# A change to a kernel

A Trainium2 kernel in raw Bass. Each change is traced through the code before it is run; then its result is given, and at the end why.

## The inputs

The reference program's inputs, by name, type and shape:

~~~text
x: float32 [16, 56, 256]
ctx_1024: float32 [16, 1500, 128]
mask_BxS2_bf1: bool [16, 1500]
L0_xattn_Wq: float32 [256, 2048]
L0_xattn_Wk: float32 [128, 1024]
L0_xattn_Wv: float32 [128, 1024]
L0_xattn_Wo: float32 [2048, 256]
L0_ffn_factors: float32 [8, 256, 256]
L0_ffn_bias: float32 [256]
L1_xattn_Wq: float32 [256, 2048]
L1_xattn_Wk: float32 [128, 2048]
L1_xattn_Wv: float32 [128, 2048]
L1_xattn_Wo: float32 [2048, 256]
L1_xattn_gq: float32 [128]
L1_xattn_gk: float32 [128]
L1_ffn_w_router: float32 [256, 16]
L1_ffn_we1: float32 [16, 256, 128]
L1_ffn_we3: float32 [16, 256, 128]
L1_ffn_we2: float32 [16, 128, 256]
L1_ffn_ws1: float32 [256, 512]
L1_ffn_ws3: float32 [256, 512]
L1_ffn_ws2: float32 [512, 256]
~~~

## The kernel

This version passes the check below. Parts that the changes do not touch are left out, as marked.

~~~python
import collections
import itertools
from collections import namedtuple
from contextlib import ExitStack
import concourse.bass as bass
from concourse import mybir
F32 = mybir.dt.float32
F32R = mybir.dt.float32r
BF16 = mybir.dt.bfloat16
U8 = mybir.dt.uint8
ALU = mybir.AluOpType
ACT = mybir.ActivationFunctionType
AX = mybir.AxisListType
B, QS, D = 16, 56, 256
S, C = 1500, 128
H, HD, G0 = 16, 128, 8
KT, NT = 125, 12
QW, HALF = H * QS, H * QS // 2
TT, NTT = 112, 8
KC = D // 128
RANK, E, HS = 8, 16, 512
NEXP = E + HS // 128
TOPK = 4
LN_EPS = 1e-5
RMS_EPS = 1e-5
MASKED = 32768.0
# ... lines 27 to 37 stand in the diff
    def add(kind, b):
        JOBS.append(Job(kind, b, made[kind, b]))
        made[kind, b] += 1
        return len(JOBS) - 1
    for b in range(B):
        for t in range(NT):
# ... lines 44 to 50 stand in the diff
    return COUNTS[kinds][n]
def job_at(kind, b, i):
    return JOBS.index(Job(kind, b, i))
def first_of(b, kind):
    return job_at(kind, b, 0)
def last_of(b, kinds):
    return max(n for t in range(NT) for n in STEP_JOBS.get((b, t), []) if JOBS[n].kind in kinds)
ORDER = [("S", 0, 0), ("S", 0, 1), ("S", 1, 0), ("S", 1, 1), ("D", 0, 0), ("D", 0, 1), ("-", 0, 0)]
ORDER += [("S", t, half) for t in range(2, NT) for half in range(2)]
assert len(ORDER) % 3 == 0
def need(eng, sem, value):
    if isinstance(value, int) and value <= 0:
        return
    eng.wait_ge(sem, value)
def layer_norm_vector(dve, m, s):
# ... lines 66 to 73 left out
    dve.reciprocal(m.rstd[:, :], m.std[:, :]).then_inc(s.ln_rstd, 1)
    dve.wait_ge(s.ln_rstd, 1)
    for j in range(NTT):
        dve.tensor_scalar(m.xn[:, j, :], m.x[:, j, :], m.meanvar[:, j, 0:1], m.rstd[:, j:j + 1],
                          ALU.subtract, ALU.mult).then_inc(s.xn, 1)
# ... lines 79 to 86 left out
PRE = [("fold", 0, i) for i in range(8)] + [("gram", 0, g) for g in range(NG)] + [("valid", 0, 0), ("turn", 0, 0), ("turn", 0, 1)]
# ... lines 88 to 96 left out
    kind, half, i = job
# ... lines 98 to 100 left out
def before_attention(nc, m, a, tag, sem):
# ... lines 102 to 104 left out
    with ExitStack() as ctx:
        sb = lambda n, sh, dt: ctx.enter_context(nc.sbuf_tensor(f"{tag}_{n}", sh, dt))
# ... lines 107 to 109 left out
        wkT0 = m.land[:, 0:G0 * C].rearrange("p (g c) -> p g c", c=C)
        nat = m.spare[0:KT, 0:NT * C].rearrange("p (t c) -> p t c", c=C)
        xn = m.xq[0:TT, :, :].rearrange("p (j a) c -> p j (a c)", a=2)
        wkT1 = sb("wkT1", [HD, H, C], F32)
        fold_hi, fold_lo = sb("fold_hi", [128, H, KC, C], F32R), sb("fold_lo", [128, H, KC, C], F32R)
# ... lines 115 to 117 left out
        msum = sb("msum", [KT, B], F32)
        masku = sb("masku", [KT, B, NT], U8)
        maskf = sb("maskf", [KT, B, NT], F32)
# ... lines 121 to 123 left out
        half_of = lambda half: slice(HALF * half, HALF * half + HALF)
        pair = lambda buf, i: buf[:, 2 * i:2 * i + 2, :, :].rearrange("p h k c -> p (h k c)")
        q_rows = lambda half, h: m.qs[:, 8 * half:8 * half + 8, h, :]
        q_first = m.qs[:, 0, :, :].rearrange("p h q -> p (h q)")
# ... lines 128 to 148 left out
        def _(act):
            def root(half):
                four = slice(4 * half, 4 * half + 4)
                act.wait_ge(s.ln_var, half + 1)
                act.activation(std[:, four], vareps[:, four], ACT.Sqrt).then_inc(s.ln_std, 1)
            for job in PRE_RING:
# ... lines 155 to 160 left out
                if job == ("q", 0, 6):
                    act.wait_ge(s.ld_land, 16)
                    act.activation(m.chi0[:, :], m.land[:, :], ACT.Copy).then_inc(s.ctx_hi, 1)
                if job == ("q", 1, 0):
                    act.wait_ge(s.on_act, copied(("q", 0, 14)))
                    act.wait_ge(s.on_dve, copied(("q", 0, 15)))
                    act.activation(m.qhi0[:, :], q_first, ACT.Copy).then_inc(s.q_hi, 1)
                if job == ("q", 1, 5):
                    act.wait_ge(s.ld_nat, 16)
                    act.wait_ge(s.ready, PRE_RING.index(("turn", 1, 1)) + 1)
                    act.activation(m.xq[:, :, :].bitcast(F32R), nat[:, :, :], ACT.Copy).then_inc(s.nat_hi, 1)
                if kind == "fold":
                    act.wait_ge(s.ready, n)
                    act.activation(pair(fold_hi, i), bank[:, :], ACT.Copy, scale=SCALE).then_inc(s.f_hi, 1)
                elif kind == "gram":
                    act.wait_ge(s.ready, n)
                    act.activation(m.norm_hi[:, 512 * i:512 * i + 512], bank[:, :], ACT.Copy).then_inc(s.g_hi, 1)
                elif kind == "turn":
                    act.wait_ge(s.ready, n)
                    act.activation(xhi[:, i, half_of(half)], bank[:, 0:HALF], ACT.Copy).then_inc(s.x_hi, 1)
                elif kind == "q" and copied_by(job) == "act":
                    act.wait_ge(s.ready, n)
                    act.activation(q_rows(half, i), bank[:, 0:HALF].rearrange("p (b q) -> p b q", q=QS), ACT.Copy).then_inc(s.on_act, 1)
        @block.gpsimd
        def _(pool):
            for i in range(NLOW):
                pool.wait_ge(s.ctx_hi, 1)
                cols = slice(S // NLOW * i, S // NLOW * (i + 1))
                pool.tensor_tensor(m.clo0[:, cols], m.land[:, cols], m.chi0[:, cols].bitcast(F32), ALU.subtract).then_inc(s.ctx_lo, 1)
# ... lines 190 to 192 left out
        def _(dve):
            def norm_sums(half):
# ... lines 195 to 200 left out
                four = slice(4 * half, 4 * half + 4)
                dve.wait_ge(s.ln_aggr, 4 * half + 4)
                dve.tensor_scalar(vareps[:, four], meanvar[:, four, 1], LN_EPS, None, ALU.add).then_inc(s.ln_var, 1)
            def norm_rows(half):
                four = slice(4 * half, 4 * half + 4)
                dve.wait_ge(s.ln_std, half + 1)
                dve.reciprocal(rstd[:, four], std[:, four]).then_inc(s.ln_rstd, 1)
                dve.wait_ge(s.ln_rstd, half + 1)
                for j in range(4 * half, 4 * half + 4):
                    if j >= 6:
                        dve.wait_ge(s.ready, PRE_RING.index(("turn", 0, 1)) + 1)
                    dve.tensor_scalar(xn[:, j % 6, :], m.x[:, j, :], meanvar[:, j, 0:1], rstd[:, j:j + 1],
                                      ALU.subtract, ALU.mult).then_inc(s.xn, 1)
            def side_job(job):
# ... lines 215 to 217 left out
                if kind == "M":
                    t, cols = i // 2, half_of(i % 2)
                    bias = m.mask_bias[:, 0, t:t + 1]
                    if t == 0:
                        dve.wait_ge(s.const, 4)
                        dve.tensor_scalar(m.top[:, cols], bank[0:KT, 0:HALF], bias, None, ALU.add).then_inc(s.side_dve, 1)
                    else:
                        dve.wait_ge(s.side_dve, n - 1)
                        dve.scalar_tensor_tensor(m.top[:, cols], bank[0:KT, 0:HALF], bias, m.top[:, cols], ALU.add, ALU.max).then_inc(s.side_dve, 1)
# ... lines 227 to 229 left out
            def make_shift():
                dve.wait_ge(s.side_dve, len(PRE_SIDE))
                dve.wait_ge(s.ld_const, 32)
                dve.tensor_tensor(m.shift0[:, :].rearrange("p (j c) -> p j c", c=TT),
                                  m.negmax[:, :].unsqueeze(2).to_broadcast([TT, QBLK, TT]),
                                  m.ident[0:TT, 0:TT].unsqueeze(1).to_broadcast([TT, QBLK, TT]),
                                  ALU.mult).then_inc(s.shift, 1)
            def twice_less_high():
                dve.wait_ge(s.nat_hi, 1)
                dve.scalar_tensor_tensor(m.xq[:, :, :], nat[:, :, :], 2.0, m.xq[:, :, :],
                                         ALU.mult, ALU.subtract).then_inc(s.xq, 1)
# ... lines 241 to 243 left out
            for job in PRE:
# ... lines 245 to 257 left out
                if job == ("gram", 0, 1):
                    dve.wait_ge(s.ld_mask, 16)
                    dve.tensor_scalar(m.mask_bias[:, :, :], masku[:, :, :], MASKED, -MASKED, ALU.mult, ALU.add).then_inc(s.const, 1)
# ... lines 261 to 270 left out
                if kind == "fold":
                    dve.wait_ge(s.f_hi, i + 1)
                    dve.scalar_tensor_tensor(pair(fold_lo, i), bank[:, :], SCALE, pair(fold_hi, i).bitcast(F32),
                                             ALU.mult, ALU.subtract).then_inc(s.on_dve, 1)
                elif kind == "gram":
                    dve.wait_ge(s.g_hi, i + 1)
                    cols = slice(512 * i, 512 * i + 512)
                    dve.tensor_tensor(m.norm_lo[:, cols], bank[:, :], m.norm_hi[:, cols].bitcast(F32),
                                      ALU.subtract).then_inc(s.on_dve, 1)
                elif kind == "valid":
                    dve.tensor_scalar(m.valid[:, :], bank[:, 0:B], 1.0, None, ALU.min).then_inc(s.on_dve, 1)
# ... lines 282 to 288 left out
        def _(pe):
# ... lines 290 to 306 left out
            for job in PRE:
# ... lines 308 to 327 left out
                elif kind == "valid":
                    pe.wait_ge(s.mcount, 2)
                    pe.wait_ge(s.const, 1)
                    last = pe.matmul(bank[:, 0:B], m.ones[0:KT, :], msum[:, :], start=True, stop=True)
# ... lines 332 to 340 left out
                    for kc in range(KC):
                        pe.matmul(bank[:, 0:HALF], fold_lo[:, i, kc, :], xhi[:, kc, half_of(half)], start=kc == 0, stop=False)
                        pe.matmul(bank[:, 0:HALF], fold_hi[:, i, kc, :], xlo[:, kc, half_of(half)], start=False, stop=False)
                        last = pe.matmul(bank[:, 0:HALF], fold_hi[:, i, kc, :], xhi[:, kc, half_of(half)],
                                         start=False, stop=kc == KC - 1)
                last.then_inc(s.ready, 1)
def batches(eng, body):
    for b in range(B):
        body(b, b % 2, b + 1 < B, b + 2 < B)
def tile_ahead(lag, b, t):
    if t + lag < NT:
        return [(b, t + lag)]
    return [(b + 1, t + lag - NT)] if b + 1 < B else []
# ... lines 354 to 360 stand in the diff
        sb = lambda n, sh, dt: ctx.enter_context(nc.sbuf_tensor(f"{tag}_{n}", sh, dt))
        psum = lambda n, sh: ctx.enter_context(nc.psum_tensor(f"{tag}_{n}", sh, F32))
        land = m.land
        chi = [m.chi0, sb("chi1", [C, S], F32R)]
        clo = [m.clo0, sb("clo1", [C, S], F32R)]
        nat = [m.spare[0:KT, 0:NT * C].rearrange("p (t c) -> p t c", c=C), sb("nat1", [KT, NT, C], F32)]
        xq = m.xq
        qhi = [m.qhi0, sb("qhi1", [C, QW], F32R)]
        qlo = [m.qlo0, sb("qlo1", [C, QW], F32R)]
        P = [sb(f"probs{i}", [KT, QW], F32) for i in range(NP)]
        acc = sb("acc", [KT, QW], F32)
        top, negmax = m.top, m.negmax
        shift = [m.shift0, sb("shift1", [TT, QW], F32R)]
        prod = [sb(f"prod{i}", [KT, 4, C], F32) for i in range(NPROD)]
# ... lines 375 to 381 stand in the diff
        block = ctx.enter_context(nc.Block())
        def bank_of(kind, t, half):
            return slots[:, ORDER.index((kind, t, half)) % 3, :]
        def wait_bank(pe, b, kind, t, half):
            at = ORDER.index((kind, t, half)) - 3
            while True:
                if at < 0:
                    b, at = b - 1, at + len(ORDER)
                if b < 0:
                    return
                kind, t, half = ORDER[at]
                if kind == "S" and b < B:
                    return pe.wait_ge(s.probs, 2 * (NT * b + t) + half + 1)
                if kind == "D" and b > 0:
                    return pe.wait_ge(s.den_out, 2 * b - 1 + half)
                at -= 3
        def side_done(eng, n):
            if JOBS[n].kind == "V":
                eng.wait_ge(s.side_act, number(n, "V"))
            else:
                eng.wait_ge(s.side_dve, number(n, "MTNA"))
        @block.sync
        def _(sp):
# ... lines 405 to 407 left out
            def load_nat(b):
                need(sp, s.pv, NT * (b - 1))
                need(sp, s.xq, b - 2)
                sp.dma_start(nat[b % 2][:, :, :], a.ctxN[b, :, :, :]).then_inc((s.ld_nat0, s.ld_nat1)[b % 2], 16)
            for b in range(1, B):
                load_nat(b)
                if b + 1 < B:
                    load_land(b + 1)
            sp.wait_ge(s.ctx_lo, NLOW * (B - 1))
            sp.dma_start(m.wvT[:, :, :], a.wvT0).then_inc(s.ld_wv, 16)
            sp.wait_ge(s.pv, NT * (B - 1))
            sp.wait_ge(s.side_pe, last_of(B - 2, "MTNA") + 1)
            sp.dma_start(m.vo[:, :, :], a.wo0).then_inc(s.ld_wo, 16)
        @block.scalar
        def _(act):
            def high_parts(b):
                need(act, s.ld_land, 16 * (b - 1))
                if b >= 2:
                    act.wait_ge(s.scores, 2 * NT * (b - 1))
                    act.wait_ge(s.side_pe, last_of(b - 2, "NA") + 1)
                act.activation(chi[b % 2][:, :], land[:, :], ACT.Copy).then_inc(s.ctx_hi, 1)
                act.activation(qhi[b % 2][:, :], m.qs[:, b, :, :].rearrange("p h q -> p (h q)"), ACT.Copy).then_inc(s.q_hi, 1)
            def nat_high(b):
                act.wait_ge((s.ld_nat0, s.ld_nat1)[b % 2], 16 * ((b + 1) // 2))
# ... lines 432 to 448 stand in the diff
                if t >= NP:
                    need(act, s.acc, (NT - 1) * b + max(1, t - NP))
                else:
                    need(act, s.acc, (NT - 1) * b + t + 1 - NP)
                for i in range(2):
                    act.wait_ge(s.scores, 2 * (NT * b + t) + i + 1)
                    act.activation(P[t % NP][:, HALF * i:HALF * i + HALF], bank_of("S", t, i)[0:KT, 0:HALF], ACT.Exp,
                                   bias=m.mask_bias[:, b, t:t + 1]).then_inc(s.probs, 1)
            def values_out(b):
                act.wait_ge(s.pv, NT * b + NT)
                dst = m.qs[:, b, :, :].rearrange("p (a h) q -> p a (h q)", a=2)
                act.activation(dst, psO[:, :, 0:HALF], ACT.Copy, scale=m.valid[:, b:b + 1]).then_inc(s.o_raw, 1)
# ... lines 461 to 467 stand in the diff
            for b in range(B):
                for t in range(NT):
                    if t == 1 and b > 0:
                        sums_out(b - 1)
                    if t == NT - 1 and b + 2 < B:
                        high_parts(b + 2)
                    for tile in tile_ahead(1, b, t):
                        exp(*tile)
                    for n in STEP_JOBS[b, t]:
                        if JOBS[n].kind == "A":
                            add_up(n)
                        if JOBS[n].kind == "V":
                            i = JOBS[n].i
                            act.wait_ge(s.side_pe, n + 1)
                            act.activation(m.vo[:, 2 * i:2 * i + 2, :], side[n % 3][:, :], ACT.Copy).then_inc(s.side_act, 1)
                values_out(b)
                norms_out(b)
                if b + 1 < B:
                    nat_high(b + 1)
            sums_out(B - 1)
        @block.gpsimd
        def _(pool):
            def context_low(b, i):
                pool.wait_ge(s.ctx_hi, b)
                cols = slice(S // NLOW * i, S // NLOW * (i + 1))
                pool.tensor_tensor(clo[b % 2][:, cols], land[:, cols], chi[b % 2][:, cols].bitcast(F32),
                                   ALU.subtract).then_inc(s.ctx_lo, 1)
            def query_low(b):
                pool.wait_ge(s.q_hi, b)
                if b >= 2:
                    pool.wait_ge(s.scores, 2 * NT * (b - 1))
                pool.tensor_tensor(qlo[b % 2][:, :], m.qs[:, b, :, :].rearrange("p h q -> p (h q)"),
                                   qhi[b % 2][:, :].bitcast(F32), ALU.subtract).then_inc(s.q_lo, 1)
            def add(b, t):
                pool.wait_ge(s.probs, 2 * (NT * b + t + 1))
                if t == 1:
                    need(pool, s.den, 2 * b)
                    pool.tensor_tensor(acc[:, :], P[0][:, :], P[1][:, :], ALU.add).then_inc(s.acc, 1)
                else:
                    pool.wait_ge(s.acc, (NT - 1) * b + t - 1)
                    pool.tensor_tensor(acc[:, :], acc[:, :], P[t % NP][:, :], ALU.add).then_inc(s.acc, 1)
            def halve(n):
# ... lines 510 to 532 stand in the diff
                        elif t == NLOW:
                            query_low(b + 1)
# ... lines 535 to 542 stand in the diff
                b, t, half = JOBS[n].b, JOBS[n].i // 2, JOBS[n].i % 2
                cols = slice(HALF * half, HALF * half + HALF)
                bank = side[n % 3][0:KT, 0:HALF]
                bias = m.mask_bias[:, b, t:t + 1]
                dve.wait_ge(s.side_pe, n + 1)
                if t == 0:
                    dve.tensor_scalar(top[:, cols], bank, bias, None, ALU.add).then_inc(s.side_dve, 1)
                else:
                    dve.wait_ge(s.side_dve, number(job_at("M", b, JOBS[n].i - 2), "MTNA"))
                    dve.scalar_tensor_tensor(top[:, cols], bank, bias, top[:, cols], ALU.add, ALU.max).then_inc(s.side_dve, 1)
            def turn_max(n):
                b, i = JOBS[n].b, JOBS[n].i
                dve.wait_ge(s.side_pe, n + 1)
# ... lines 556 to 558 left out
                if i == 1:
                    dve.wait_ge(s.side_dve, number(n, "MTNA"))
                    need(dve, s.scores, 2 * NT * (b - 1))
                    dve.tensor_tensor(shift[b % 2][:, :].rearrange("p (j c) -> p j c", c=TT),
                                      negmax[:, :].unsqueeze(2).to_broadcast([TT, QBLK, TT]),
                                      m.ident[0:TT, 0:TT].unsqueeze(1).to_broadcast([TT, QBLK, TT]),
                                      ALU.mult).then_inc(s.shift, 1)
            def twice_less_high(b):
                dve.wait_ge(s.nat_hi, b)
                dve.scalar_tensor_tensor(xq[:, :, :].bitcast(F32), nat[b % 2][:, :, :], 2.0, xq[:, :, :].bitcast(F32),
                                         ALU.mult, ALU.subtract).then_inc(s.xq, 1)
            def multiply(n):
                kind, b, i = JOBS[n]
                at = number(n, kind) - 1
                if n == first_of(b, "N"):
# ... lines 574 to 594 stand in the diff
                elif JOBS[n].kind == "T":
                    turn_max(n)
                elif JOBS[n].kind == "A":
                    multiply(n)
                elif JOBS[n].kind == "N":
                    multiply(n)
                    if JOBS[n].i >= LAG_N:
                        add_up(JOBS[n].b, JOBS[n].i - LAG_N)
            for b in range(B):
                for t in range(NT):
                    jobs = STEP_JOBS[b, t]
                    if t == 0 and b > 0:
                        if b + 1 < B:
# ... lines 608 to 618 stand in the diff
                if half == 0 and t == 0:
                    need(pe, s.ctx_lo, NLOW * b)
                    need(pe, s.q_lo, b)
                    need(pe, s.shift, b)
                wait_bank(pe, b, "S", t, half)
                keys = slice(KT * t, KT * t + KT)
                cols = slice(HALF * half, HALF * half + HALF)
                out = bank_of("S", t, half)[0:KT, 0:HALF]
                pe.matmul(out, clo[b % 2][:, keys], qhi[b % 2][:, cols], start=True, stop=False)
                pe.matmul(out, chi[b % 2][:, keys], qlo[b % 2][:, cols], start=False, stop=False)
                pe.matmul(out, chi[b % 2][:, keys], qhi[b % 2][:, cols], start=False, stop=False)
                pe.matmul(out, m.ones_r[:, :], shift[b % 2][:, cols], start=False, stop=True).then_inc(s.scores, 1)
            def values_half(b, t, half):
                if half == 0:
                    pe.wait_ge(s.probs, 2 * (NT * b + t + 1))
                    if t == 0:
                        need(pe, (s.ld_nat0, s.ld_nat1)[b % 2], 16 * ((b + 1) // 2))
                        need(pe, s.o_raw, b)
                cols = slice(HALF * half, HALF * half + HALF)
                last = pe.matmul(psO[:, half, 0:HALF], nat[b % 2][:, t, :], P[t % NP][:, cols], start=t == 0, stop=t == NT - 1)
                if half == 1:
                    last.then_inc(s.pv, 1)
            def sums(b):
                pe.wait_ge(s.acc, (NT - 1) * (b + 1))
                for half in range(2):
                    wait_bank(pe, b + 1, "D", 0, half)
                    pe.matmul(bank_of("D", 0, half)[:, 0:HALF], m.ones[0:KT, :], acc[:, HALF * half:HALF * half + HALF],
                              start=True, stop=True).then_inc(s.den, 1)
            def side_job(n):
                kind, b, i = JOBS[n]
# ... lines 649 to 654 left out
                        pe.wait_ge(s.ctx_hi, b)
                        pe.wait_ge(s.q_hi, b)
                    last = pe.matmul(bank[0:KT, 0:HALF], chi[b % 2][:, KT * t:KT * t + KT],
                                     qhi[b % 2][:, HALF * half:HALF * half + HALF], start=True, stop=True)
                elif kind == "T":
                    if i == 0:
                        side_done(pe, last_of(b - 1, "M"))
                    for c in range(4):
                        j = 4 * i + c
                        last = pe.transpose(bank[0:TT, KT * c:KT * c + KT], top[:, TT * j:TT * j + TT], m.ident[0:KT, 0:KT])
                elif kind == "V":
                    pe.wait_ge(s.ld_wv, 16)
                    pe.wait_ge(s.ld_wo, 16)
# ... lines 668 to 674 stand in the diff
                last.then_inc(s.side_pe, 1)
            for half in range(2):
                scores_half(0, 0, half)
            for b in range(B):
                for t in range(NT):
                    jobs = list(STEP_JOBS[b, t])
                    def side_jobs(count):
                        for n in jobs[:count]:
                            side_job(n)
                        del jobs[:count]
                    for half in range(2):
                        for tile in tile_ahead(1, b, t):
                            scores_half(*tile, half)
                        if half == 1 and t == 0 and b > 0:
                            sums(b - 1)
                        side_jobs(len(jobs) // (4 - half))
                    values_half(b, t, 0)
                    side_jobs(len(jobs) // 2)
                    values_half(b, t, 1)
                    side_jobs(len(jobs))
            sums(B - 1)
def second_attention(nc, m, a, tag, sem):
    s = semaphores(sem, tag, [
        "ld_land", "ld_nat0", "ld_nat1", "ctx_hi", "ctx_lo", "q_hi", "q_lo", "scores", "scaled", "probs", "pv", "acc",
        "den", "inv", "o_raw", "o_done", "fold_pe", "fold_act", "fold_dve", "y_pe", "y_act"])
    LAG, NP = 2, 3
    with ExitStack() as ctx:
        sb = lambda n, sh, dt: ctx.enter_context(nc.sbuf_tensor(f"{tag}_{n}", sh, dt))
        psum = lambda n, sh: ctx.enter_context(nc.psum_tensor(f"{tag}_{n}", sh, F32))
        land = m.land
        chi = [sb(f"chi{i}", [C, S], F32R) for i in range(2)]
        clo = [sb(f"clo{i}", [C, S], F32R) for i in range(2)]
        nat = [m.nat0, sb("nat1", [KT, NT, C], F32)]
        qhi = [sb(f"qhi{i}", [C, QW], F32R) for i in range(2)]
        qlo = [sb(f"qlo{i}", [C, QW], F32R) for i in range(2)]
        scaled = [sb(f"scaled{i}", [KT, QW], F32) for i in range(2)]
        P = [sb(f"probs{i}", [KT, QW], F32) for i in range(NP)]
        acc = sb("acc", [KT, QW], F32)
        inv = sb("inv", [C, 2, HALF], F32)
# ... lines 714 to 720 left out
        def _(sp):
# ... lines 722 to 724 left out
            def load_nat(b, par):
                need(sp, s.pv, NT * (b - 1))
# ... lines 727 to 735 left out
        def _(act):
            def high_parts(b, par):
                need(act, s.ld_land, 16 * b)
                need(act, s.scores, NT * (b - 1))
                act.activation(chi[par][:, :], land[:, :], ACT.Copy).then_inc(s.ctx_hi, 1)
                act.activation(qhi[par][:, :], m.qs[:, bass.ds(b, 1), :, :].rearrange("p o h q -> p (o h q)"),
                               ACT.Copy).then_inc(s.q_hi, 1)
            def exp(b, par, t):
                need(act, s.pv, NT * b + t + 1 - NP)
                if t >= NP:
                    need(act, s.acc, (NT - 1) * b + max(1, t - NP))
                else:
                    need(act, s.acc, (NT - 1) * b + t + 1 - NP)
                act.wait_ge(s.scaled, NT * b + t + 1)
                act.activation(P[t % NP][:, :], scaled[t % 2][:, :], ACT.Exp).then_inc(s.probs, 1)
            def values_out(b):
                act.wait_ge(s.pv, NT * b + NT)
                dst = m.qs[:, bass.ds(b, 1), :, :].rearrange("p o (a h) q -> p (o a) (h q)", a=2)
                act.activation(dst, psO[:, :, 0:HALF], ACT.Copy).then_inc(s.o_raw, 1)
# ... lines 755 to 763 left out
            def keep_fold(i):
                act.wait_ge(s.fold_pe, i + 1)
                act.activation(fold_rows(i), fold_bank(i), ACT.Copy).then_inc(s.fold_act, 1)
# ... lines 767 to 773 left out
            act.wait_ge(s.ctx_lo, B)
            for i in range(KC):
                act.wait_ge(s.y_pe, i + 1)
                act.activation(land[:, HALF * i:HALF * i + HALF], slots[:, 0, i, 0:HALF], ACT.Copy).then_inc(s.y_act, 1)
        @block.gpsimd
        def _(pool):
# ... lines 780 to 782 left out
            def add(b, par, t):
                pool.wait_ge(s.probs, NT * b + t + 1)
                if t == 1:
                    need(pool, s.den, b)
                    pool.tensor_tensor(acc[:, :], P[0][:, :], P[1][:, :], ALU.add).then_inc(s.acc, 1)
                else:
                    pool.wait_ge(s.acc, (NT - 1) * b + t - 1)
                    pool.tensor_tensor(acc[:, :], acc[:, :], P[t % NP][:, :], ALU.add).then_inc(s.acc, 1)
# ... lines 791 to 799 left out
        def _(dve):
            def scale_scores(b, par, t):
                dve.wait_ge(s.scores, NT * b + t + 1)
                need(dve, s.probs, NT * b + t - 1)
                src = slots[0:KT, t % 2, :, 0:HALF].rearrange("p a (h q) -> p a h q", q=QS)
                rk = m.rk[:, bass.ds(b, 1), t, :].rearrange("p o (a h) -> p (o a) h", a=2).unsqueeze(3)
                dve.tensor_tensor(scaled[t % 2][:, :].rearrange("p (a h q) -> p a h q", a=2, q=QS), src,
                                  rk.to_broadcast([KT, 2, H // 2, QS]), ALU.mult).then_inc(s.scaled, 1)
            def query_low(b, par):
                dve.wait_ge(s.q_hi, b + 1)
                dve.tensor_tensor(qlo[par][:, :], m.qs[:, bass.ds(b, 1), :, :].rearrange("p o h q -> p (o h q)"),
                                  qhi[par][:, :].bitcast(F32), ALU.subtract).then_inc(s.q_lo, 1)
            def invert(b):
                dve.wait_ge(s.den, b + 1)
                need(dve, s.o_done, 2 * b)
                for half in range(2):
                    dve.reciprocal(inv[:, half, :], norm_banks[:, half, 0:HALF]).then_inc(s.inv, 1)
            def normalise(b):
                dve.wait_ge(s.o_raw, b + 1)
                o = m.qs[:, bass.ds(b, 1), :, :].rearrange("p o (a h) q -> p (o a) (h q)", a=2)
                for half in range(2):
                    dve.wait_ge(s.inv, 2 * b + half + 1)
                    dve.tensor_tensor(o[:, half, :], inv[:, half, :], o[:, half, :], ALU.mult).then_inc(s.o_done, 1)
            def body(b, par, nxt, nxt2):
                start = isinstance(b, int) and b == 0
                for t in range(NT):
                    for bt, tt in tile_ahead(LAG, b, t):
                        scale_scores(bt, bt % 2, tt)
                    if t == 0 and not start:
                        invert(b - 1)
                    if t == 1 and not start:
                        normalise(b - 1)
# ... lines 832 to 844 left out
            invert(B - 1)
            normalise(B - 1)
        @block.tensor
        def _(pe):
            def scores_half(b, par, t, half):
# ... lines 850 to 854 left out
                keys = slice(KT * t, KT * t + KT)
                cols = slice(HALF * half, HALF * half + HALF)
                out = slots[0:KT, t % 2, half, 0:HALF]
                pe.matmul(out, clo[par][:, keys], qhi[par][:, cols], start=True, stop=False)
                pe.matmul(out, chi[par][:, keys], qlo[par][:, cols], start=False, stop=False)
                last = pe.matmul(out, chi[par][:, keys], qhi[par][:, cols], start=False, stop=True)
                if half == 1:
                    last.then_inc(s.scores, 1)
            def values_half(b, par, t, half):
                if half == 0:
                    pe.wait_ge(s.probs, NT * b + t + 1)
                    if t == 0:
                        need(pe, (s.ld_nat0, s.ld_nat1)[par], 8 * (b + par))
                        need(pe, s.o_raw, b)
# ... lines 869 to 871 left out
                cols = slice(HALF * half, HALF * half + HALF)
                last = pe.matmul(psO[:, half, 0:HALF], nat[par][:, t, :], P[t % NP][:, cols], start=t == 0, stop=t == NT - 1)
                if half == 1:
                    last.then_inc(s.pv, 1)
            def sums(b):
                pe.wait_ge(s.acc, (NT - 1) * (b + 1))
                need(pe, s.inv, 2 * b)
# ... lines 879 to 881 left out
                for half in range(2):
                    last = pe.matmul(norm_banks[:, half, 0:HALF], m.ones[0:KT, :], acc[:, HALF * half:HALF * half + HALF],
                                     start=True, stop=True)
                last.then_inc(s.den, 1)
# ... lines 886 to 902 left out
            def values_fold(i, heads):
                for h in heads:
                    last = pe.matmul(slots[:, 0, i, 0:HALF], m.vo[:, h, 128 * i:128 * i + 128], m.qs[:, 0:8, h, :], start=h == 0, stop=h == H - 1)
# ... lines 906 to 914 left out
            pe.wait_ge(s.scaled, NT * B)
            pe.wait_ge(s.o_done, B)
            values_fold(0, range(0, 4))
            sums(B - 1)
# ... lines 919 to 940 left out
def layer_norm_half_vector(dve, m, s, half):
# ... lines 942 to 947 left out
    four = slice(4 * half, 4 * half + 4)
# ... lines 949 to 951 left out
    dve.reciprocal(m.rstd[:, four], m.std[:, four]).then_inc(s.ln_rstd, 1)
    dve.wait_ge(s.ln_rstd, half + 1)
    for j in tiles:
        dve.tensor_scalar(m.xn[:, j, :], m.x[:, j, :], m.meanvar[:, j, 0:1], m.rstd[:, j:j + 1],
                          ALU.subtract, ALU.mult).then_inc(s.xn, 1)
def layer_norm_half_scalar(act, m, s, half):
    four = slice(4 * half, 4 * half + 4)
    act.wait_ge(s.ln_var, half + 1)
    act.activation(m.std[:, four], m.vareps[:, four], ACT.Sqrt).then_inc(s.ln_std, 1)
def between_layers(nc, m, a, tag, sem):
# ... lines 962 to 965 left out
    with ExitStack() as ctx:
        sb = lambda n, sh, dt: ctx.enter_context(nc.sbuf_tensor(f"{tag}_{n}", sh, dt))
# ... lines 968 to 973 left out
        wkT = sb("wkT", [HD, H, C], F32)
# ... lines 975 to 985 left out
        qs_of = lambda half, h: m.qs[:, 8 * half:8 * half + 8, h, :]
        wide = lambda bank: bank[:, 0:HALF].rearrange("p (b q) -> p b q", q=QS)
        @block.sync
        def _(sp):
            sp.dma_start(fac[:, :, :, :], a.factors).then_inc(s.ld_fac, 16)
            sp.dma_start(bias[:, :], a.bias.to_broadcast([TT, D])).then_inc(s.ld_bias, 16)
# ... lines 992 to 1001 left out
        def _(pool):
# ... lines 1003 to 1006 left out
            for half in range(2):
                pool.wait_ge(s1.xn, 4 * half + 4)
                four = m.x[:, 4 * half:4 * half + 4, :]
                pool.tensor_tensor(four, four, bias[:, :].unsqueeze(1).to_broadcast([TT, 4, D]), ALU.add).then_inc(s.bias, 1)
        @block.scalar
        def _(act):
# ... lines 1013 to 1015 left out
            def round_inverse(half):
                act.wait_ge(s.rinv, half + 1)
                act.wait_ge(s.zero, 4)
                act.activation(rhi[half][0:H, :], rinv[half][:, :], ACT.Copy).then_inc(s.r_hi, 1)
            act.activation(ident_r[:, :], m.ident[:, :], ACT.Copy).then_inc(s.ident_r, 1)
            for job in MID:
                kind, half, i = job
                cols = slice(HALF * half, HALF * half + HALF)
# ... lines 1024 to 1039 left out
                if kind == "y":
                    act.activation(yT[:, i, cols], bank[:, 0:HALF], ACT.Copy).then_inc(s.on_act, 1)
                elif kind in ("t1", "t2"):
                    act.activation(m.xnT[:, i, cols], bank[:, 0:HALF], ACT.Copy).then_inc(s.on_act, 1)
                elif kind == "q":
                    need(act, s.ms, H * half + i - 1)
                    act.activation(sq[i % 2][:, :], bank[:, 0:HALF], ACT.Square).then_inc(s.sq, 1)
                    act.activation(qs_of(half, i), wide(bank), ACT.Copy).then_inc(s.on_act, 1)
                else:
                    act.activation(qs_of(half, i), wide(bank), ACT.Copy).then_inc(s.on_act, 1)
        @block.vector
        def _(dve):
            def invert(half):
                dve.wait_ge(s.std, half + 1)
                dve.reciprocal(rinv[half][:, :], std[half][:, :]).then_inc(s.rinv, 1)
                dve.wait_ge(s.r_hi, half + 1)
                dve.wait_ge(s.zero, 4)
                dve.tensor_tensor(rlo[half][0:H, :], rinv[half][:, :], rhi[half][0:H, :].bitcast(F32), ALU.subtract).then_inc(s.r_lo, 1)
# ... lines 1058 to 1060 left out
            dve.tensor_scalar(gain[:, :], gains[:, 0:1], gains[:, 1:2], SCALE, ALU.mult, ALU.mult).then_inc(s.gain, 1)
            for job in RING:
# ... lines 1063 to 1065 left out
                if job == ("r", 0, 0):
                    invert(0)
                    dve.wait_ge(s.gain, 1)
                    dve.wait_ge(s.rk_std, 1)
                if job == ("r", 0, 12):
                    invert(1)
# ... lines 1072 to 1079 left out
                elif kind == "f":
                    dve.wait_ge(s.bias, half + 1)
                    two = m.x[:, 4 * half + 2 * i:4 * half + 2 * i + 2, :]
                    dve.scalar_tensor_tensor(two, bank[0:TT, :].rearrange("p (j d) -> p j d", d=D), float(RANK) ** -0.5, two,
                                             ALU.mult, ALU.add).then_inc(s.on_dve, 1)
# ... lines 1085 to 1088 left out
                else:
# ... lines 1090 to 1093 left out
                    dve.scalar_tensor_tensor(qn[i % 2][:, :].rearrange("p (b q) -> p b q", q=QS), wide(bank), gain[:, 0:1],
                                             qs_of(half, i), ALU.mult, ALU.mult).then_inc(s.on_dve, 1)
                    if half == 0:
                        dve.reciprocal(m.rk[:, i, :, :], m.rk[:, i, :, :]).then_inc(s.rk_inv, 1)
        @block.tensor
        def _(pe):
            for job in MID:
                kind, half, i = job
                cols = slice(HALF * half, HALF * half + HALF)
# ... lines 1103 to 1137 left out
                elif kind == "q":
# ... lines 1139 to 1141 left out
                    for kc in range(KC):
                        last = pe.matmul(bank[:, 0:HALF], wq[:, kc, HD * i:HD * i + HD], m.xnT[:, kc, cols],
                                         start=kc == 0, stop=kc == KC - 1)
                elif kind == "r":
                    pe.wait_ge(s.r_lo, half + 1)
                    pe.wait_ge(s.ident_r, 1)
                    one = ident_r[:, i:i + 1].to_broadcast([128, 128])
# ... lines 1149 to 1164 left out
def group_of(u):
    return next(g for g, (units, half) in enumerate(GROUPS) if u in units)
# ... lines 1167 to 1170 left out
def after_attention(nc, m, a, out, tag, sem):
    s = semaphores(sem, tag, LN_SEMAPHORES + ["ld_r", "ld_e", "pad", "o_pe", "o_dve", "y_pe", "y_act", "t_pe", "t_act", "x_hi", "x_lo",
                 "route", "logit", "exp", "best", "rest", "rt", "cw", "w_hi", "w_lo", "h1", "h3", "silu", "hid", "h_hi", "h_lo", "y", "add", "st_out"])
    with ExitStack() as ctx:
        sb = lambda n, sh, dt: ctx.enter_context(nc.sbuf_tensor(f"{tag}_{n}", sh, dt))
# ... lines 1176 to 1196 left out
        half_of = lambda half: slice(HALF * half, HALF * half + HALF)
# ... lines 1198 to 1206 left out
        def _(sp):
# ... lines 1208 to 1215 left out
            for half in range(2):
                for i in range(2):
                    sp.wait_ge(s.add, 4 * (len(GROUPS) - 2 + half) + 2 * i + 2)
                    tiles = slice(4 * half + 2 * i, 4 * half + 2 * i + 2)
# ... lines 1220 to 1222 left out
        def _(act):
            def weights_high(e):
# ... lines 1225 to 1227 left out
                act.activation(whi[e % NW][:, :], we[e % NWE][:, :], ACT.Copy).then_inc(s.w_hi, 1)
            def tokens_high(half):
                for kc in range(KC):
                    n = 2 * half + kc
                    act.wait_ge(s.t_pe, n + 1)
                    act.activation(m.xnT[:, kc, half_of(half)], bank_t(n)[:, 0:HALF], ACT.Copy).then_inc(s.t_act, 1)
                act.wait_ge(s.t_act, 2 * half + 2)
                act.activation(xhi[:, :, half_of(half)], m.xnT[:, :, half_of(half)], ACT.Copy).then_inc(s.x_hi, 1)
            def values_out(i):
                act.wait_ge(s.y_pe, i + 1)
                act.activation(yT[1][:, i, :], bank_y(i)[:, 0:HALF], ACT.Copy).then_inc(s.y_act, 1)
# ... lines 1239 to 1242 left out
            def hidden_high(u):
# ... lines 1244 to 1246 left out
                act.activation(hhi[u % NPART][:, :], hid[u % NHID][:, :], ACT.Copy).then_inc(s.h_hi, 1)
# ... lines 1248 to 1294 left out
        def _(dve):
# ... lines 1296 to 1301 left out
            def hidden(u):
# ... lines 1303 to 1305 left out
                dve.tensor_tensor(hid[u % NHID][:, :], bank_h3(u)[:, 0:HALF], silu[u % 2][:, :], ALU.mult).then_inc(s.hid, 1)
# ... lines 1307 to 1312 left out
            def add_rows(g, i):
# ... lines 1314 to 1317 left out
                for j in range(2 * i, 2 * i + 2):
                    weight = 1.0 / (TOPK + 1.0) if e < SHARED else cw[:, 4 * half + j, e - SHARED:e - SHARED + 1]
                    row = m.x[:, 4 * half + j, :]
                    dve.scalar_tensor_tensor(row, bank_out(half, j), weight, row, ALU.mult, ALU.add).then_inc(s.add, 1)
            def norm_sums(half):
# ... lines 1323 to 1328 left out
                four = slice(4 * half, 4 * half + 4)
                dve.wait_ge(s.ln_aggr, 4 * half + 4)
                dve.tensor_scalar(m.vareps[:, four], m.meanvar[:, four, 1], LN_EPS, None, ALU.add).then_inc(s.ln_var, 1)
            def norm_rows(half):
                four = slice(4 * half, 4 * half + 4)
                dve.wait_ge(s.ln_std, half + 1)
                dve.reciprocal(m.rstd[:, four], m.std[:, four]).then_inc(s.ln_rstd, 1)
                dve.wait_ge(s.ln_rstd, half + 1)
                for j in range(4 * half, 4 * half + 4):
                    dve.tensor_scalar(m.xn[:, j, :], m.x[:, j, :], m.meanvar[:, j, 0:1], m.rstd[:, j:j + 1],
                                      ALU.subtract, ALU.mult).then_inc(s.xn, 1)
            def logits():
# ... lines 1341 to 1344 left out
                dve.tensor_tensor(lsub[:, :, :], lg, lmax[:, :].unsqueeze(2).to_broadcast([TT, NTT, E]),
# ... lines 1346 to 1356 left out
            def weights():
# ... lines 1358 to 1362 left out
                dve.reciprocal(rtop[:, :], top[:, :]).then_inc(s.rt, 1)
                dve.wait_ge(s.rt, 3)
                dve.scalar_tensor_tensor(cw[:, :, :], sel[:, :, :], TOPK / (TOPK + 1.0),
                                         rtop[:, :].unsqueeze(2).to_broadcast([TT, NTT, E]), ALU.mult, ALU.mult).then_inc(s.cw, 1)
# ... lines 1367 to 1403 left out
        def _(pe):
            def gates(u):
# ... lines 1406 to 1409 left out
                for which, bank, made, free in ((0, bank_h1(u), s.h1, s.silu), (1, bank_h3(u), s.h3, s.hid)):
                    need(pe, free, u - 1)
                    for kc in range(KC):
                        rows = slice(256 * which + 128 * kc, 256 * which + 128 * kc + 128)
# ... lines 1414 to 1416 left out
                    last.then_inc(made, 1)
            def rows_out(g):
# ... lines 1419 to 1423 left out
                for j in range(4):
                    tokens = slice(TT * j, TT * j + TT)
# ... lines 1426 to 1436 left out
            for kind, i in SEQ:
# ... lines 1438 to 1441 left out
                elif kind == "o":
# ... lines 1443 to 1445 left out
                    for c in range(4):
                        at = TT * (2 * (i % 2) + c // 2)
                        last = pe.transpose(bank_o(i)[0:TT, 128 * c:128 * c + 128], yT[half][:, c % 2, at:at + TT], m.ident[:, :])
                    last.then_inc(s.o_pe, 1)
                elif kind == "y":
                    for h in range(H):
                        last = pe.matmul(bank_y(i)[:, 0:HALF], m.vo[:, h, 128 * i:128 * i + 128], m.qs[:, 8:16, h, :],
# ... lines 1453 to 1473 left out
def build(nc, a, out):
    with ExitStack() as ctx:
        sb = lambda n, sh, dt: ctx.enter_context(nc.sbuf_tensor(n, sh, dt))
        sem = lambda n: ctx.enter_context(nc.semaphore(n))
        m = Buffers()
        m.qs = sb("qs", [128, B, H, QS], F32)
        m.rk = sb("rk", [KT, B, NT, H], F32)
# ... lines 1481 to 1494 left out
        m.land = kept.enter_context(nc.sbuf_tensor("land", [C, S], F32))
        m.vo = m.spare[:, :].rearrange("p (h d) -> p h d", d=D)
        m.wvT = m.land[:, 0:G0 * C].rearrange("p (g c) -> p g c", c=C)
        with ExitStack() as only:
            for_first = lambda n, sh, dt: only.enter_context(nc.sbuf_tensor(n, sh, dt))
            m.ones_r = for_first("ones_r", [TT, KT], F32R)
            m.mask_bias = for_first("mask_bias", [KT, B, NT], F32)
            m.valid = for_first("valid", [128, B], F32)
            m.norm_hi = for_first("norm_hi", [C, NG * 512], F32R)
            m.norm_lo = for_first("norm_lo", [C, NG * 512], F32R)
            m.chi0, m.clo0 = for_first("chi0", [C, S], F32R), for_first("clo0", [C, S], F32R)
            m.qhi0, m.qlo0 = for_first("qhi0", [C, QW], F32R), for_first("qlo0", [C, QW], F32R)
            m.top, m.negmax = for_first("top", [KT, QW], F32), for_first("negmax", [TT, QBLK], F32)
            m.shift0 = for_first("shift0", [TT, QW], F32R)
            m.xq = for_first("xq", [KT, NT, C], F32)
            before_attention(nc, m, a, "pre", sem)
            first_attention(nc, m, a, "l0", sem)
        with ExitStack() as early:
            m.wvT1 = early.enter_context(nc.sbuf_tensor("wvT1", [HD, H, C], F32))
            m.nat0 = early.enter_context(nc.sbuf_tensor("nat0", [KT, NT, C], F32))
# ... lines 1515 to 1558 left out
~~~

## The check

Each version is built for the chip and then run in the instruction-level simulator with its race detector on. The run must end, and the outputs must be finite and agree with the reference within bounds. A version can fail by a data race, a semaphore race, a deadlock, NaN or inf, wrong values, a read of memory that it has not written, or a refusal by the build. The simulator fills memory that was never written with NaN and refuses most reads of bytes that still belong to an earlier tile. The race detector takes semaphore waits and drains, with what follows from them, as order. Queue order serves between TensorE's matmuls and transposes, except in the row-tile case below; on another engine it does not order a compute instruction's write after an earlier compute instruction's read, whatever the distance. It also counts as data races, when nothing orders them, two engines on one PSUM bank and 32-partition quadrant, reads included; two matmuls from different row tiles of one tiling mode into one bank and quadrant; and two Pool instructions in which different Q7 cores both read or both write the same 16 partitions, the cores being counted from each operand's start partition. A wait on an engine's compute instruction covers its earlier compute instructions. Most reads of SBUF or PSUM bytes last written under another tensor's name are refused, padding included.

## Change 1, to the kernel above

~~~diff
--- before.py
+++ after.py
@@ -27,11 +27,12 @@
 SCALE = float(HD) ** -0.5
 QBLK = 8
 NG = 4
-DVE_G = 3
 NPROD, NPROD_ACT, LAG_N, NLOW = 4, 2, 3, 4
-NBLK = NT * DVE_G
+BLOCKS_N = [(t, g) for t in range(NT) for g in range(3 - t % 2)]
+BLOCKS_A = [(t, g) for t in range(NT) for g in range(3 - t % 2, NG)]
+NBLK, NBLK_A = len(BLOCKS_N), len(BLOCKS_A)
 Job = namedtuple("Job", "kind b i")
-STEPS = ["MNMNM", "MNAMNMN", "NMNAMNNM", "NMANMNM", "NMNAMNNM", "NMNAMNM", "ANMNNMN", "NNMANMN", "NAMNNMA", "NTANTNN", "ANNA", ""]
+STEPS = ["MNMNM", "MNAMNMN", "NMNAMNAM", "NMANMAM", "NMNAMNAM", "NMNAMNM", "ANMNAMN", "NAMNAMN", "NAMNNMA", "NTANTNA", "ANNA", ""]
 JOBS, STEP_JOBS = [], {}
 def plan():
     made = collections.Counter()
@@ -44,7 +45,7 @@
             STEP_JOBS[b, t] = [add(kind, b + 1 if kind in "MT" else b) for kind in STEPS[t] if kind in "NA" or b + 1 < B]
             if b == B - 1 and 3 <= t < 3 + G0:
                 STEP_JOBS[b, t].append(add("V", b))
-    assert all(made[kind, b] == (n if kind in "NA" or b > 0 else 0) for b in range(B) for kind, n in zip("MTNA", (2 * NT, 2, NBLK, NT)))
+    assert all(made[kind, b] == (n if kind in "NA" or b > 0 else 0) for b in range(B) for kind, n in zip("MTNA", (2 * NT, 2, NBLK, NBLK_A)))
 plan()
 COUNTS = {kinds: list(itertools.accumulate(job.kind in kinds for job in JOBS)) for kinds in ("N", "A", "V", "MTNA")}
 def number(n, kinds):
@@ -354,7 +355,7 @@
 def first_attention(nc, m, a, tag, sem):
     s = semaphores(sem, tag, [
         "ld_land", "ld_nat0", "ld_nat1", "ctx_hi", "ctx_lo", "q_hi", "q_lo", "nat_hi", "xq", "shift",
-        "scores", "probs", "pv", "acc", "den", "den_out", "neg", "inv", "o_raw", "o_done",
+        "scores", "probs", "pv", "acc", "den", "den_out", "inv", "o_raw", "o_done",
         "ld_wv", "ld_wo", "side_pe", "side_dve", "side_act", "half_sum", "sum_dve", "sum_act", "rk_pre"])
     NP = 3
     with ExitStack() as ctx:
@@ -375,7 +376,6 @@
         prod_act = [sb(f"prod_act{i}", [KT, 4, C], F32) for i in range(NPROD_ACT)]
         msq = sb("msq", [KT, NT, H], F32)
         den = sb("den", [C, 2, HALF], F32)
-        neg = sb("neg", [C, 1], F32)
         side = [psum(f"side{i}", [128, 512]) for i in range(3)]
         slots = psum("slots", [128, 3, 512])
         psO = psum("psO", [128, 2, 512])
@@ -432,17 +432,17 @@
                 act.wait_ge(s.side_dve, number(last_of(b - 1, "NA"), "MTNA"))
                 act.activation(xq[:, :, :].bitcast(F32R), nat[b % 2][:, :, :], ACT.Copy).then_inc(s.nat_hi, 1)
             def add_up(n):
-                b, t, at = JOBS[n].b, JOBS[n].i, number(n, "A") - 1
+                b, (t, g), at = JOBS[n].b, BLOCKS_A[JOBS[n].i], number(n, "A") - 1
                 act.wait_ge(s.side_dve, number(n, "MTNA"))
-                if t == 0:
+                if JOBS[n].i == 0:
                     need(act, s.rk_pre, b)
                 for c in range(4):
                     whole = prod_act[at % NPROD_ACT][:, c, :]
-                    last = act.activation(whole, whole, ACT.Copy, accum_out=msq[:, t, 12 + c:13 + c])
+                    last = act.activation(whole, whole, ACT.Copy, accum_out=msq[:, t, 4 * g + c:4 * g + c + 1])
                 last.then_inc(s.sum_act, 1)
             def norms_out(b):
                 act.wait_ge(s.sum_dve, NBLK * (b + 1))
-                act.wait_ge(s.sum_act, NT * (b + 1))
+                act.wait_ge(s.sum_act, NBLK_A * (b + 1))
                 act.activation(m.rk[:, b, :, :], msq[:, :, :], ACT.Copy, bias=RMS_EPS, scale=1.0 / HD).then_inc(s.rk_pre, 1)
             def exp(b, t):
                 need(act, s.pv, NT * b + t + 1 - NP)
@@ -461,7 +461,7 @@
             def sums_out(b):
                 for half in range(2):
                     act.wait_ge(s.den, 2 * b + half + 1)
-                    need(act, s.o_done, 4 * b)
+                    need(act, s.o_done, 2 * b)
                     act.activation(den[:, half, :], bank_of("D", 0, half)[:, 0:HALF], ACT.Copy).then_inc(s.den_out, 1)
             exp(0, 0)
             high_parts(1)
@@ -510,23 +510,10 @@
                 buf = prod[(number(n, "N") - 1) % NPROD]
                 pool.wait_ge(s.side_dve, number(n, "MTNA"))
                 pool.tensor_tensor(buf[:, :, 0:C // 2], buf[:, :, 0:C // 2], buf[:, :, C // 2:C], ALU.add).then_inc(s.half_sum, 1)
-            def normalise(b, i):
-                pool.wait_ge(s.o_raw, b + 1)
-                pool.wait_ge(s.den_out, 2 * b + i // 2 + 1)
-                cols = slice(HALF // 2 * i, HALF // 2 * (i + 1))
-                o = m.qs[:, b, :, :].rearrange("p h q -> p (h q)")[:, cols]
-                part = den[:, :, :].rearrange("p a c -> p (a c)")[:, cols]
-                pool.tensor_tensor(part, part, neg[:, :].to_broadcast([C, HALF // 2]), ALU.pow).then_inc(s.inv, 1)
-                pool.wait_ge(s.inv, 4 * b + i + 1)
-                pool.tensor_tensor(o, o, part, ALU.mult).then_inc(s.o_done, 1)
-            pool.memset(neg[:, :], -1.0).then_inc(s.neg, 1)
-            pool.wait_ge(s.neg, 1)
             for b in range(B):
                 for t in range(NT):
                     if t > 0:
                         add(b, t)
-                    if b > 0 and 6 <= t < 10:
-                        normalise(b - 1, t - 6)
                     if b + 1 < B:
                         if t < NLOW:
                             context_low(b + 1, t)
@@ -535,8 +522,6 @@
                     for n in STEP_JOBS[b, t]:
                         if JOBS[n].kind == "N":
                             halve(n)
-            for i in range(4):
-                normalise(B - 1, i)
         @block.vector
         def _(dve):
             def keep_max(n):
@@ -574,21 +559,25 @@
                     need(dve, s.xq, b)
                 if kind == "N":
                     need(dve, s.sum_dve, at + 1 - NPROD)
-                    to, t = prod[at % NPROD], i // DVE_G
+                    to, (t, g) = prod[at % NPROD], BLOCKS_N[i]
                 else:
                     need(dve, s.sum_act, at + 1 - NPROD_ACT)
-                    to, t = prod_act[at % NPROD_ACT], i
+                    to, (t, g) = prod_act[at % NPROD_ACT], BLOCKS_A[i]
                 dve.wait_ge(s.side_pe, n + 1)
                 bank = side[n % 3][0:KT, :].rearrange("p (h c) -> p h c", c=C)
                 xt = xq[:, t, :].bitcast(F32)
                 dve.tensor_tensor(to[:, :, :], bank, xt.unsqueeze(1).to_broadcast([KT, 4, C]),
                                   ALU.mult).then_inc(s.side_dve, 1)
             def add_up(b, i):
-                t, g, at = i // DVE_G, i % DVE_G, NBLK * b + i
+                (t, g), at = BLOCKS_N[i], NBLK * b + i
                 if i == 0:
                     need(dve, s.rk_pre, b)
                 dve.wait_ge(s.half_sum, at + 1)
                 dve.tensor_reduce(msq[:, t, 4 * g:4 * g + 4], prod[at % NPROD][:, :, 0:C // 2], AX.X, ALU.add).then_inc(s.sum_dve, 1)
+            def invert(b, j):
+                dve.wait_ge(s.den_out, 2 * b + j // 4 + 1)
+                part = den[:, j // 4, TT * (j % 4):TT * (j % 4) + TT]
+                dve.reciprocal(part, part).then_inc(s.inv, 1)
             def side_job(n):
                 if JOBS[n].kind == "M":
                     keep_max(n)
@@ -608,11 +597,17 @@
                             side_job(jobs[0])
                             jobs = jobs[1:]
                         twice_less_high(b)
-                    for n in jobs:
+                    for at, n in enumerate(jobs):
                         side_job(n)
+                        if at == 3 and b > 0 and 2 <= t < 2 + QBLK:
+                            invert(b - 1, t - 2)
+                    if b == B - 1 and 2 <= t < 2 + QBLK and len(jobs) < 4:
+                        invert(b - 1, t - 2)
                     if t == NT - 1:
                         for i in range(NBLK - LAG_N, NBLK):
                             add_up(b, i)
+            for j in range(QBLK):
+                invert(B - 1, j)
         @block.tensor
         def _(pe):
             def scores_half(b, t, half):
@@ -668,7 +663,7 @@
                     for c in range(2):
                         last = pe.matmul(bank[:, D * c:D * c + D], m.wvT[:, i, :], m.vo[:, 2 * i + c, :], start=True, stop=True)
                 else:
-                    t, g = (i // DVE_G, i % DVE_G) if kind == "N" else (i, DVE_G)
+                    t, g = (BLOCKS_N if kind == "N" else BLOCKS_A)[i]
                     keys, cols = slice(KT * t, KT * t + KT), slice(512 * g, 512 * g + 512)
                     pe.matmul(bank[0:KT, :], chi[b % 2][:, keys], m.norm_lo[:, cols], start=True, stop=False)
                     last = pe.matmul(bank[0:KT, :], chi[b % 2][:, keys], m.norm_hi[:, cols], start=False, stop=True)
~~~

### Trace

1. The diff, in order.
- Constants: `DVE_G` goes. `BLOCKS_N` and `BLOCKS_A` split the 48 (t, g) blocks, `NBLK_A` appears, and `STEPS` changes.
- The assert in `plan` takes `NBLK_A`.
- Semaphore `neg` and buffer `neg` [128, 1] go.
- `add_up` on scalar indexes `msq` by (t, g); `norms_out` waits `NBLK_A * (b + 1)`.
- `sums_out` waits `s.o_done` at 2b instead of 4b.
- Pool loses `normalise`, its memset and both of its call sites.
- Vector: `multiply` and `add_up` take (t, g) from the lists. `invert` is new (reciprocal over 112 columns of `den`, increments `s.inv`), and is called inside the loop and after it.
- PE: the N/A branch takes (t, g) from the lists.

2. Do the plan's counts hold? `range(3 - t % 2)` gives 3 blocks for even t and 2 for odd t: 6·3 + 6·2 = 30 N. A has 1 and 2: 6 + 12 = 18. N per step string is 2, 3, 3, 2, 3, 3, 3, 3, 3, 3, 2, 0 = 30. A is 0, 1, 2, 2, 2, 1, 2, 2, 2, 2, 2, 0 = 18. M is 3 in each of the first six strings and 2 in each of the next three, so 24 = 2·NT. T is 2. The assert holds.

3. Do the `msq` columns tile correctly? For t = 0, N covers g 0 to 2 (columns 0 to 11) and A covers g = 3 (12 to 15). For t = 1, N covers columns 0 to 7 and A covers 8 to 15 through `4 * g + c`. For t = 11 the split is the same as for t = 1. The two writers are disjoint. `norms_out` waits `sum_dve` at 30(b+1) and `sum_act` at 18(b+1), which match one increment per block. The first block of the next batch waits on `s.rk_pre` in both helpers, since both test index 0. PE, `multiply` and the adders read the same lists, so one block means one (t, g) everywhere. This closes.

4. Can two A jobs in a step overrun `prod_act`? `need(dve, s.sum_act, at + 1 - NPROD_ACT)` asks that block at − 2 be summed before its buffer is rewritten. The scalar engine sums each A after `act.wait_ge(s.side_dve, number(n, "MTNA"))`. The second A of a step needs only an A from an earlier step; the scalar engine reaches that after the exp of a tile whose scores PE has issued ahead. No cycle appears here.

5. Is `invert` ordered against its producers? At b = 1, t = 2, j = 0, vector waits `s.den_out` ≥ 2·0 + 0 + 1 = 1, raised by the scalar copy of half 0 into `den`. At j = 4 it waits ≥ 2. The columns are `TT * (j % 4)`, at 0, 112, 224 and 336, ending at 448 = HALF, so eight pieces cover both halves. The operation is an fp32 SBUF reciprocal in place, on one engine, over disjoint pieces, which VectorE supports.

6. Does every piece get called once? For t = 2 to 9 the strings hold at least 7 jobs when b < 15, so index 3 exists. In the last batch M and T are filtered: t = 2 leaves N, N, A, N, A, which is 5; t = 3 leaves N, A, N, A plus a V, which is 5. The `len(jobs) < 4` branch is exclusive with index 3. The wait is met when scalar runs `sums_out(b - 1)` at t = 1, behind PE's `sums(b - 1)` at t = 0. For batch 0 this closes.

7. What went with the removed pool block? It held these lines: `pool.wait_ge(s.o_raw, b + 1)`, the `s.den_out` wait, the pow that raised `s.inv`, and `pool.tensor_tensor(o, o, part, ALU.mult).then_inc(s.o_done, 1)`. The pow has a replacement in `invert`. Has the multiply one? The new vector lines contain only `dve.reciprocal(part, part)`; no line reads `m.qs` for a multiply by `den`. The scalar `values_out` scales by `m.valid`, not by the inverse sum.

8. Who now raises `s.o_done` of this semaphore set? In the old code four pool increments per batch matched `need(act, s.o_done, 4 * b)` exactly, so no other producer was counted. In the new code pool's loop holds `add`, `context_low`, `query_low` and `halve`, none with `o_done`. Vector raises `side_dve`, `sum_dve`, `shift`, `xq` and `inv`. Scalar raises `probs`, `o_raw`, `rk_pre`, `den_out` and its copies. PE raises `scores`, `pv`, `den` and `side_pe`. The left-out lines here sit in `load_land`'s neighbourhood, in `turn_max` before `if i == 1`, and at the head of PE's `side_job`; the old count of four per batch leaves no room for an increment there. The `s.o_done` of `second_attention` belongs to another `semaphores(sem, tag, ...)` set.

9. Where does the wait bite? `sums_out(0)` calls `need(act, s.o_done, 0)`, which returns at once because the value is not positive. At b = 2, t = 1 scalar calls `sums_out(1)`: after `s.den` ≥ 3 it runs `need(act, s.o_done, 2)`. The counter is 0 and stays 0, so the scalar queue stops there.

10. Does everything else then stop? Scalar has issued exp for tile (2, 1) but not for (2, 2). PE's `values_half` for t = 2 waits on `s.probs`, pool's `add(2, 2)` waits on `s.probs`, and vector's `invert(1, 0)` waits on `s.den_out` ≥ 3, which is the increment behind the stuck wait. Nothing left can raise `o_done`.

11. Could a race be met before that point? `den` in batch 0 is written by scalar, then inverted by vector behind `den_out`; the next scalar write is the stuck one. The other changed accesses keep their waits (steps 3 and 4). Space shrinks by removing `neg`.

12. Weighing. The missing multiply would leave un-normalised values, but those never reach an output. The wait on `s.o_done` at 2 fails on every schedule, in batch 2, so the forecast is that the kernel hangs.

Verdict before the run: it deadlocks (chance of passing: 2 in 100).

### Result

The version deadlocked.

~~~text
DeadlockException: Deadlock detected!
simulate(): machine quiescent with 44 timeline(s) still parked — deadlock:
  core 0 I-10957: parked on SemWait { wait: SyncWait { sync_type: semaphore, id: 145, ant_name: Some("l0_den_out"), wait_mode: sem_ge_imm, wait_value: Some(3), wait_reg: None }, receive_overhead_ns: 29 }
  core 0 I-10
~~~

## Trying a fix

Steps 7 to 9 found it. The cut message parks I-10957 on `l0_den_out` at 3, vector's wait in `invert(1, 0)`: 2·1 + 0 + 1. Scalar's `need(act, s.o_done, 2)` withholds that increment. A repair must supply the multiply of `m.qs` and two `o_done` increments per batch; pool has `o_done`'s old place.

~~~diff
--- before.py
+++ after.py
@@ -511,8 +511,15 @@
                 pool.wait_ge(s.side_dve, number(n, "MTNA"))
                 pool.tensor_tensor(buf[:, :, 0:C // 2], buf[:, :, 0:C // 2], buf[:, :, C // 2:C], ALU.add).then_inc(s.half_sum, 1)
+            def normalise(b, half):
+                pool.wait_ge(s.o_raw, b + 1)
+                pool.wait_ge(s.inv, QBLK * b + 4 * half + 4)
+                o = m.qs[:, b, :, :].rearrange("p h q -> p (h q)")[:, HALF * half:HALF * half + HALF]
+                pool.tensor_tensor(o, o, den[:, half, :], ALU.mult).then_inc(s.o_done, 1)
             for b in range(B):
                 for t in range(NT):
                     if t > 0:
                         add(b, t)
+                    if b > 0 and t in (6, 10):
+                        normalise(b - 1, (t - 6) // 4)
                     if b + 1 < B:
                         if t < NLOW:
@@ -523,4 +530,6 @@
                         if JOBS[n].kind == "N":
                             halve(n)
+            for half in range(2):
+                normalise(B - 1, half)
         @block.vector
         def _(dve):
~~~

Each batch now gives two `o_done` increments, matching `2 * b`. Four reciprocals per half make `s.inv` reach 8b + 4 and 8b + 8; vector issues them by steps 5 and 9, before pool's calls at 6 and 10, so no cycle appears. Scalar's next write of `den` follows both multiplies, and no buffer is added. The remaining risk is a fault in batches 2 to 15, which the hang hid, above all the last batch with its filtered jobs. Chance of passing: 90 in 100.

The patched version passed the check.

The run confirms that two multiplies per batch satisfy `need(act, s.o_done, 2 * b)` and keep the values right; it was not made on a chip. The patch cures the fault and keeps the split, `invert` and all else of the change. "vector's wait in `invert(1, 0)`" misreads the message: vector is still in step (2, 1), on `side_pe`. The parked wait is PE's, in `wait_bank` for tile (2, 2), half 0: 2·2 − 1 + 0.

## Why change 1 failed

The deciding rule, that a wait needs an instruction to raise its semaphore to the awaited value, follows from the code. Before the change, four Pool increments per batch met a wait at 4b; the change halved the wait and dropped every increment. The Trainium skill's page on debugging hangs lists unsatisfiable semaphore waits as a usual cause of kernel hangs, so a chip would hang too (not run).

The trace in hindsight. Steps 8 and 9 decided it.

Step 10 is false about where the other engines stop. "PE's `values_half` for t = 2 waits on `s.probs`": PE parks earlier, in step (2, 1), at `wait_bank`, whose slot entry ("S", 2, 0) comes three after ("D", 0, 0) in `ORDER`. So "pool's `add(2, 2)` waits" and "vector's `invert(1, 0)` waits" are not reached either: in that step vector stops on `side_pe` and Pool stops in `halve` on `side_dve`.

Step 8 rested partly on left-out lines, through the old count of four. The patched version, which adds two increments per batch, passes, which agrees with that count. It also supplies the multiply that step 7 found missing.

To carry over. When a change removes or moves code that raises semaphores, list every semaphore the code raised and, for each wait that remains, check that the increments left can reach the awaited value, starting with the first batch whose wait value is positive.
